# Cross-attention value product of batch 0 split into two query halves with a continuous context-tile ring, and the runtime choice between two matmul forms removed

A Trainium2 kernel in raw Bass, reviewed for correctness before it was run.

## The reference

~~~python
import numpy as np
import jax
import jax.numpy as jnp
def _softmax(x, axis=-1):
    return jax.nn.softmax(x, axis=axis)
def _gelu(x):
    return jax.nn.gelu(x, approximate=True)
def _silu(x):
    return jax.nn.silu(x)
def _sigmoid(x):
    return jax.nn.sigmoid(x)
def _layernorm(x, axis=-1, eps=1e-05):
    m = jnp.mean(x, axis=axis, keepdims=True)
    v = jnp.var(x, axis=axis, keepdims=True)
    return (x - m) / jnp.sqrt(v + eps)
def _scatter_add(tgt, idx, src, axis=0):
    return tgt.at[idx].add(src)
def _segment_sum(src, seg, n):
    return jax.ops.segment_sum(src, seg, n)
kernel_name = 'mk_decoder_postln_d1_seqx_r4_2cb7d6'
def setup_inputs(seed: int=0):
    np.random.seed(seed)
    _w = jnp.asarray
    def _rec_inputs():
        import jax
        import jax.numpy as jnp
        _rk = jax.random.key(seed)
        x = -0.000125 + 0.9999 * jax.random.normal(jax.random.fold_in(_rk, 1), (2, 512, 512), jnp.float32)
        _lenS = 512 - jax.random.randint(jax.random.fold_in(_rk, 7), (2,), 0, max(1, 512 // 4) + 1, jnp.int32)
        _lenS2 = 1024 - jax.random.randint(jax.random.fold_in(_rk, 8), (2,), 0, max(1, 1024 // 4) + 1, jnp.int32)
        _ctx_2048P = jax.random.normal(jax.random.fold_in(_rk, 11), (2, 16, 512), jnp.float32)
        _ctx_2048c = jax.random.dirichlet(jax.random.fold_in(_rk, 511), 0.3 * jnp.ones((16,), jnp.float32), (2, 1024))
        _ctx_2048t = jnp.einsum('bsk,bkd->bsd', _ctx_2048c, _ctx_2048P)
        _ctx_2048t = _ctx_2048t * jax.lax.rsqrt(jnp.mean(jnp.square(_ctx_2048t)) + 1e-12) * 0.953939
        ctx_2048 = 0.00139358 + 0.999369 * (_ctx_2048t + 0.3 * jax.random.normal(jax.random.fold_in(_rk, 611), (2, 1024, 512), jnp.float32))
        return (x, ctx_2048)
    x, ctx_2048 = _rec_inputs()
    def _L0_attn_setup():
        import jax, jax.numpy as jnp
        import numpy as np
        BLOCK = 32
        NUM_HEADS = 16
        HEAD_DIM = 128
        FP4_GRID = jnp.array([0.0, 0.5, 1.0, 1.5, 2.0, 3.0, 4.0, 6.0], dtype=jnp.float32)
        def quantize_to_mxfp4(w, block_size=BLOCK):
            D, F = w.shape
            blocks = w.reshape(D // block_size, block_size, F)
            amax = jnp.max(jnp.abs(blocks), axis=1)
            e = jnp.floor(jnp.log2(jnp.maximum(amax, 1e-12) / 6.0))
            scale = jnp.exp2(e)
            v = blocks / scale[:, None, :]
            idx = jnp.argmin(jnp.abs(jnp.abs(v)[..., None] - FP4_GRID), axis=-1)
            codes = jnp.sign(v) * FP4_GRID[idx]
            return (codes.reshape(D, F).astype(jnp.float32), scale.astype(jnp.float32))
        def _mxfp4_matmul(x, codes, scales, block_size=BLOCK):
            w = codes * jnp.repeat(scales, block_size, axis=0)
            return x @ w
        key = jax.random.key(seed)
        ks = jax.random.split(key, 9)
        B, S, D = (2, 512, 512)
        feat = NUM_HEADS * HEAD_DIM
        x = jax.random.normal(ks[0], (B, S, D), dtype=jnp.float32)
        def make_w(k, din, dout):
            w = jax.random.normal(k, (din, dout), dtype=jnp.float32) * (1.0 / np.sqrt(din))
            return quantize_to_mxfp4(w, BLOCK)
        wq_codes, wq_scales = make_w(ks[1], D, feat)
        wk_codes, wk_scales = make_w(ks[2], D, feat)
        wv_codes, wv_scales = make_w(ks[3], D, feat)
        wo_codes, wo_scales = make_w(ks[4], feat, D)
        bq = jnp.zeros((feat,), jnp.float32)
        bk = jnp.zeros((feat,), jnp.float32)
        bv = jnp.zeros((feat,), jnp.float32)
        bo = jnp.zeros((D,), jnp.float32)
        return {'x': x, 'wq_codes': wq_codes, 'wq_scales': wq_scales, 'bq': bq, 'wk_codes': wk_codes, 'wk_scales': wk_scales, 'bk': bk, 'wv_codes': wv_codes, 'wv_scales': wv_scales, 'bv': bv, 'wo_codes': wo_codes, 'wo_scales': wo_scales, 'bo': bo}
    _L0_attn_all = _L0_attn_setup()
    _L0_attn_in = {k: v for k, v in _L0_attn_all.items() if k in ('wq_codes', 'wq_scales', 'bq', 'wk_codes', 'wk_scales', 'bk', 'wv_codes', 'wv_scales', 'bv', 'wo_codes', 'wo_scales', 'bo')}
    del _L0_attn_all
    def _L0_xattn_setup():
        import jax, jax.numpy as jnp
        import numpy as np
        key = jax.random.key(seed)
        k = jax.random.split(key, 6)
        B, S, D, NKV = (4, 1024, 512, 64)
        inv = D ** (-0.5)
        return {'x': jax.random.normal(k[0], (B, S, D), jnp.float32), 'W_qkv': jax.random.normal(k[1], (3 * D, D), jnp.float32) * inv, 'W_o': jax.random.normal(k[2], (D, D), jnp.float32) * inv, 'beta_q': jnp.array(1.0, jnp.float32), 'beta_k': jnp.array(1.0, jnp.float32), 'gate': jnp.array(0.0, jnp.float32), 'log_tau': jnp.array(0.0, jnp.float32), 'K_mem': jax.random.normal(k[3], (B, NKV, D), jnp.float32), 'V_mem': jax.random.normal(k[4], (B, NKV, D), jnp.float32), 'clip_k': 54}
    _L0_xattn_all = _L0_xattn_setup()
    _L0_xattn_in = {k: v for k, v in _L0_xattn_all.items() if k in ('W_qkv', 'W_o', 'beta_q', 'beta_k', 'gate', 'log_tau')}
    del _L0_xattn_all
    def _L0_ffn_setup():
        import jax, jax.numpy as jnp
        import numpy as np
        HIDDEN = 512
        INTER = 2048
        BATCH, LOCAL_SEQ = (2, 1024)
        key = jax.random.key(seed)
        k1, k2, k3 = jax.random.split(key, 3)
        h_shard = jax.random.normal(k1, (BATCH, LOCAL_SEQ, HIDDEN), dtype=jnp.float32)
        w_gate_up = jax.random.normal(k2, (2 * INTER, HIDDEN), dtype=jnp.float32) * 0.02
        w_down = jax.random.normal(k3, (HIDDEN, INTER), dtype=jnp.float32) * 0.02
        return {'h_shard': h_shard, 'w_gate_up': w_gate_up, 'w_down': w_down}
    _L0_ffn_all = _L0_ffn_setup()
    _L0_ffn_in = {k: v for k, v in _L0_ffn_all.items() if k in ('w_gate_up', 'w_down')}
    del _L0_ffn_all
    return {'x': x, 'ctx_2048': ctx_2048, 'L0_attn_wq_codes': _L0_attn_in['wq_codes'], 'L0_attn_wq_scales': _L0_attn_in['wq_scales'], 'L0_attn_bq': _L0_attn_in['bq'], 'L0_attn_wk_codes': _L0_attn_in['wk_codes'], 'L0_attn_wk_scales': _L0_attn_in['wk_scales'], 'L0_attn_bk': _L0_attn_in['bk'], 'L0_attn_wv_codes': _L0_attn_in['wv_codes'], 'L0_attn_wv_scales': _L0_attn_in['wv_scales'], 'L0_attn_bv': _L0_attn_in['bv'], 'L0_attn_wo_codes': _L0_attn_in['wo_codes'], 'L0_attn_wo_scales': _L0_attn_in['wo_scales'], 'L0_attn_bo': _L0_attn_in['bo'], 'L0_xattn_W_qkv': _L0_xattn_in['W_qkv'], 'L0_xattn_W_o': _L0_xattn_in['W_o'], 'L0_xattn_beta_q': _L0_xattn_in['beta_q'], 'L0_xattn_beta_k': _L0_xattn_in['beta_k'], 'L0_xattn_gate': _L0_xattn_in['gate'], 'L0_xattn_log_tau': _L0_xattn_in['log_tau'], 'L0_ffn_w_gate_up': _L0_ffn_in['w_gate_up'], 'L0_ffn_w_down': _L0_ffn_in['w_down']}
def reference(x, ctx_2048, L0_attn_wq_codes, L0_attn_wq_scales, L0_attn_bq, L0_attn_wk_codes, L0_attn_wk_scales, L0_attn_bk, L0_attn_wv_codes, L0_attn_wv_scales, L0_attn_bv, L0_attn_wo_codes, L0_attn_wo_scales, L0_attn_bo, L0_xattn_W_qkv, L0_xattn_W_o, L0_xattn_beta_q, L0_xattn_beta_k, L0_xattn_gate, L0_xattn_log_tau, L0_ffn_w_gate_up, L0_ffn_w_down):
    import jax
    import jax.numpy as jnp
    def _L0_attn_ref(x, wq_codes, wq_scales, bq, wk_codes, wk_scales, bk, wv_codes, wv_scales, bv, wo_codes, wo_scales, bo):
        import jax, jax.numpy as jnp
        import numpy as np
        BLOCK = 32
        NUM_HEADS = 16
        HEAD_DIM = 128
        FP4_GRID = jnp.array([0.0, 0.5, 1.0, 1.5, 2.0, 3.0, 4.0, 6.0], dtype=jnp.float32)
        def quantize_to_mxfp4(w, block_size=BLOCK):
            D, F = w.shape
            blocks = w.reshape(D // block_size, block_size, F)
            amax = jnp.max(jnp.abs(blocks), axis=1)
            e = jnp.floor(jnp.log2(jnp.maximum(amax, 1e-12) / 6.0))
            scale = jnp.exp2(e)
            v = blocks / scale[:, None, :]
            idx = jnp.argmin(jnp.abs(jnp.abs(v)[..., None] - FP4_GRID), axis=-1)
            codes = jnp.sign(v) * FP4_GRID[idx]
            return (codes.reshape(D, F).astype(jnp.float32), scale.astype(jnp.float32))
        def _mxfp4_matmul(x, codes, scales, block_size=BLOCK):
            w = codes * jnp.repeat(scales, block_size, axis=0)
            return x @ w
        B, S, D = x.shape
        q = _mxfp4_matmul(x, wq_codes, wq_scales) + bq
        k = _mxfp4_matmul(x, wk_codes, wk_scales) + bk
        v = _mxfp4_matmul(x, wv_codes, wv_scales) + bv
        q = q.reshape(B, S, NUM_HEADS, HEAD_DIM)
        k = k.reshape(B, S, NUM_HEADS, HEAD_DIM)
        v = v.reshape(B, S, NUM_HEADS, HEAD_DIM)
        scores = jnp.einsum('bqhd,bkhd->bhqk', q, k) / jnp.sqrt(jnp.float32(HEAD_DIM))
        attn = jax.nn.softmax(scores, axis=-1)
        out = jnp.einsum('bhqk,bkhd->bqhd', attn, v).reshape(B, S, NUM_HEADS * HEAD_DIM)
        return _mxfp4_matmul(out, wo_codes, wo_scales) + bo
    def _L0_xattn_ref(x, W_qkv, W_o, beta_q, beta_k, gate, log_tau, K_mem, V_mem, clip_k):
        import jax, jax.numpy as jnp
        import numpy as np
        D = x.shape[-1]
        scale = D ** (-0.5)
        qkv = x @ W_qkv.T
        Q = qkv[..., :D]
        alpha = jax.nn.sigmoid(gate)
        tau = jnp.exp(log_tau)
        coef = (alpha * beta_q + (1.0 - alpha) * beta_k) * scale * tau
        scores = coef * jnp.einsum('bsd,bnd->bsn', Q, K_mem)
        scores = scores - jnp.max(scores, axis=-1, keepdims=True)
        thr = jax.lax.top_k(scores, clip_k)[0][..., -1:]
        scores = jnp.where(scores < thr, -jnp.inf, scores)
        att = jax.nn.softmax(scores, axis=-1)
        out = jnp.einsum('bsn,bnd->bsd', att, V_mem)
        return out @ W_o.T
    def _L0_ffn_ref(h_shard, w_gate_up, w_down):
        import jax, jax.numpy as jnp
        import numpy as np
        HIDDEN = 512
        INTER = 2048
        BATCH, LOCAL_SEQ = (2, 1024)
        batch, local_seq, hidden = h_shard.shape
        gate_up = jnp.einsum('bsh,oh->bso', h_shard, w_gate_up)
        gate, up = jnp.split(gate_up, 2, axis=-1)
        h = jax.nn.silu(gate) * up
        out = jnp.einsum('bsi,hi->bsh', h, w_down)
        return out
    x = _layernorm(x + _L0_attn_ref(x, L0_attn_wq_codes, L0_attn_wq_scales, L0_attn_bq, L0_attn_wk_codes, L0_attn_wk_scales, L0_attn_bk, L0_attn_wv_codes, L0_attn_wv_scales, L0_attn_bv, L0_attn_wo_codes, L0_attn_wo_scales, L0_attn_bo), axis=-1)
    x = _layernorm(x + _L0_xattn_ref(x, L0_xattn_W_qkv, L0_xattn_W_o, L0_xattn_beta_q, L0_xattn_beta_k, L0_xattn_gate, L0_xattn_log_tau, ctx_2048, ctx_2048, 54), axis=-1)
    x = _layernorm(x + _L0_ffn_ref(x, L0_ffn_w_gate_up, L0_ffn_w_down), axis=-1)
    return x
_drawn_inputs = setup_inputs
def setup_inputs(seed=0):
    import zlib
    import numpy as np
    out = dict(_drawn_inputs(seed))
    spreads = {'L0_attn_bq': (0.0, 0.8),
     'L0_attn_bk': (0.0, 0.8),
     'L0_attn_bv': (0.0, 0.1),
     'L0_attn_bo': (0.0, 0.1)}
    factors = {'L0_attn_wq_scales': 2.869, 'L0_attn_wk_scales': 2.863}
    for name, (base, spread) in spreads.items():
        noise = np.random.default_rng([zlib.crc32(name.encode()), seed]).standard_normal(out[name].shape)
        drawn = base * np.exp(spread * noise) if base else spread * noise
        out[name] = jnp.asarray(drawn.astype(out[name].dtype))
    for name, factor in factors.items():
        out[name] = (out[name] * factor).astype(out[name].dtype)
    return out
~~~

## The kernel before

This version passed the check below.

Parts that the change does not touch are left out, as marked.

~~~python
from contextlib import ExitStack
import concourse.bass as bass
from concourse import mybir
F32 = mybir.dt.float32
F32R = mybir.dt.float32r
BF16 = mybir.dt.bfloat16
ALU = mybir.AluOpType
ACT = mybir.ActivationFunctionType
AX = mybir.AxisListType.X
NB, S, D = 2, 512, 512
NH, HD = 16, 128
SC = float(HD) ** -0.5
NK = 1024
TOPK = 54
NM = 16
EPS = 1e-5
class Queue:
    def __init__(self, sem):
        self.sem = sem
        self.items = []
        self.n = 0
    def add(self, fn, waits, inc):
        if inc:
            self.n += 1
        self.items.append((waits, fn, inc))
        return (self.sem, self.n)
    def emit(self, eng, a=0, b=None, reached=None, exact=False):
        reached = {} if reached is None else reached
        for item in self.items[a:b]:
            for waits, fn, inc in item[exact] if len(item) == 2 else [item]:
                for sem, v in waits:
                    if reached.get(id(sem), 0) < v:
                        reached[id(sem)] = v
                        eng.wait_ge(sem, v)
                if fn is None:
                    continue
                ins = fn(eng)
                if inc:
                    ins.then_inc(self.sem, 1)
        return reached
def flat(ws):
    out = []
    for w in ws:
        if w is None:
            continue
        if isinstance(w, list):
            out += flat(w)
        else:
            out.append(w)
    return out
def decoder_layer(nc, xT, xn, wq, sq, wk, sk, wv, sv, wo, so, bqk, bv, bo,
                  xwq, xwo, ctxT, ctxn, scal, wg, wu, wd, out):
    with ExitStack() as top:
        def sem(name):
            return top.enter_context(nc.semaphore(name))
        pe, act, dve, pool = (Queue(sem(n)) for n in ("s_pe", "s_act", "s_dve", "s_pool"))
        sp = Queue(None)
        def op(q, fn, *waits):
            return q.add(fn, flat(waits), True)
        class Slot:
            def __init__(self, name):
                self.sem = sem(name)
                self.n = 0
            def load(self, dst, src, *waits):
                self.n += 1
                s = self.sem
                sp.add(lambda e: e.dma_start(dst, src).then_inc(s, 16), flat(waits), False)
                return (s, 16 * self.n)
        def mm_weights(outp, pairs, *waits, at={}):
            ws = flat(waits)
            def form(idx):
                return [((ws if i == idx[0] else []) + flat(at.get(i, [])),
                         lambda e, i=i: e.matmul(outp, pairs[i][0], pairs[i][1], start=i == idx[0], stop=i == idx[-1]),
                         i == idx[-1]) for i in idx]
            n = len(pairs)
            pe.n += 1
            pe.items.append((form(range(n)), form([i for i in range(n) if i % 3 != 2])))
            return (pe.sem, pe.n)
        def mm(outp, pairs, *waits, start=True, stop=True, at={}):
            ws = flat(waits)
            k = len(pairs)
            for i, (a, b) in enumerate(pairs):
                st, sp_ = start and i == 0, stop and i == k - 1
                last = i == k - 1
                def f(e, a=a, b=b, st=st, sp_=sp_):
                    return e.matmul(outp, a, b, start=st, stop=sp_)
                tok = pe.add(f, (ws if i == 0 else []) + flat(at.get(i, [])), last)
            return tok
        def three(ah, al, bh, bl):
            return [(al, bh), (ah, bh), (ah, bl)]
        P = [top.enter_context(nc.psum_tensor(f"p{i}", [128, 512], F32)) for i in range(8)]
        def sbt(ctx, name, shape, dt=F32):
            return ctx.enter_context(nc.sbuf_tensor(name, shape, dt))
        acc = sbt(top, "acc", [128, 8, 512])
        ident = sbt(top, "ident", [128, 128])
        bqk_t = sbt(top, "bqk_t", [128, 32])
        bv_t = sbt(top, "bv_t", [128, 16])
        nms = sbt(top, "nms", [128, 4])
        rs = sbt(top, "rs", [128, 4])
        ri = sbt(top, "ri", [128, 4])
        fl = sbt(top, "fl", [128, 32])
        fm = sbt(top, "fm", [128, 1])
        flag = sbt(top, "flag", [1, 1])
        dm = sbt(top, "dm", [128, 1])
        eps_t = sbt(top, "eps_t", [128, 1])
        sc_t = sbt(top, "sc_t", [128, 4])
        cf = sbt(top, "cf", [128, 8])
        st6 = sbt(top, "st6", [128, 8, 6])
        mv = sbt(top, "mv", [128, 8, 2])
        sd = sbt(top, "sd", [128, 8])
        rstd = sbt(top, "rstd", [128, 8])
        m8 = sbt(top, "m8", [128, 2, 8])
        nmx = sbt(top, "nmx", [128, 8])
        rsx = sbt(top, "rsx", [128, 8])
        rix = sbt(top, "rix", [128, 8])
        t_id0 = op(pool, lambda e: e.memset(ident[:, :], 0.0))
        t_id = op(pool, lambda e: e.affine_select(
            out=ident[:, :], in_=ident[:, :], compare_op=ALU.not_equal, fill=1.0, base=0,
            pattern=[[-1, 128]], channel_multiplier=1), t_id0)
        t_eps = op(pool, lambda e: e.memset(eps_t[:, :], EPS))
        R1 = sbt(top, "R1", [128, 3 * 4096], F32R)
        WV = sbt(top, "WV", [128, 2, 4, 512], F32R)
        V = sbt(top, "V", [128, 2, 2, 4, 512], F32R)
        XT = R1[:, 0:8192].rearrange("p (b x k c) -> p b x k c", b=2, x=2, k=4)
        WQK = R1[:, 8192:12288].rearrange("p (s w x k c) -> p s w x k c", s=2, w=2, x=2, k=4)
        RAW = sbt(top, "RAW", [128, 4, 512])
        SCL = sbt(top, "SCL", [128, 4, 512])
        SX0 = sbt(top, "SX0", [128, 1024])
        ph1 = ExitStack()
        WO = sbt(ph1, "WO", [128, 2, 2, 2, 512], F32R)
        QK = sbt(ph1, "QK", [128, 2, 2, 2, 512], F32R)
        OT = sbt(ph1, "OT", [128, 4, 2, 512], F32R)
        PT = sbt(ph1, "PT", [128, 2, 4, 512], F32R)
        PR = sbt(ph1, "PR", [128, 3, 512])
        BO = sbt(ph1, "BO", [128, 512])
        JK = sbt(ph1, "JK", [128, 2, 512], BF16)
# ... lines 137 to 139 left out
        acc_s = Slot("s_acc")
        t_b = misc_s.load(bqk_t[:, :], bqk)
        t_b = misc_s.load(bv_t[:, :], bv)
        t_b = misc_s.load(sc_t[:, :], scal)
        T_BIAS = t_b
        raw_free = [None] * 4
        npiece = [0]
        W = {}
        pend = []
        seen = []
        region = []
        def second_parts():
            assert len(seen) == 32
            t = op(dve, lambda e: e.reduce_sum(fm[:, :], fl[:, :], AX), seen)
            k, ps = fbank()
            t = op(pe, lambda e: e.transpose(ps[0:1, 0:128], fm[:, 0:1], ident[:, :]), t, bank[5 + k], t_id)
            bank[5 + k] = op(dve, lambda e: e.reduce_sum(flag[:, :], ps[0:1, 0:128], AX), t)
            T[("flag",)] = bank[5 + k]
        def piece_a(key, hi, lo, src, ssrc, sview, free, em, el):
            n = npiece[0]
            npiece[0] += 1
            k = n % 4
            td = raw_s[k].load(RAW[:, k, :], src, raw_free[k])
            ts = scl_s[k].load(SCL[:, k, 0:sview], ssrc, raw_free[k])
            raw = RAW[:, k, :]
            if sview == 128:
                rv = raw.rearrange("p (a c) -> p a c", a=4)
                sv_ = SCL[:, k, 0:128].unsqueeze(1).to_broadcast((128, 4, 128))
            else:
                rv, sv_ = raw, SCL[:, k, :]
            tm = op(em, lambda e: e.tensor_tensor(rv, rv, sv_, ALU.mult), td, ts)
            th = op(act, lambda e: e.activation(hi, raw, ACT.Copy), tm, free)
            def b():
                tl = op(el, lambda e: e.tensor_tensor(lo, raw, hi, ALU.subtract), th, free)
                raw_free[k] = tl
                W.setdefault(key, []).extend([th, tl])
                if key[0] == "v" and key[1] < 4 or key[0] == "o" and key[1] < 8:
                    c = len(seen)
                    raw_free[k] = op(act, lambda e: e.activation(raw, lo.bitcast(F32), ACT.Abs,
                                                                 accum_out=fl[:, c:c + 1]), tl)
                    seen.append(raw_free[k])
            pend.append(b)
        def flush():
            while pend:
                pend.pop(0)()
        def prep_qk(j, w, em=None, el=None):
            h, s = j % 16, j % 2
            src, ss = ((wq, sq), (wk, sk))[w]
            hi = WQK[:, s, w, 0].rearrange("p a c -> p (a c)")
            lo = WQK[:, s, w, 1].rearrange("p a c -> p (a c)")
            piece_a(("qk", j, w), hi, lo, src[h], bc8(ss, h), 128, T.get(("proj", j - 2, w)),
                    em or pool, el or pool)
        def bc8(ss, h):
            return ss[:, h * 128:(h + 1) * 128].unsqueeze(1).to_broadcast((16, 8, 128))
        def prep_v(G, kt, em=None, el=None):
            g = G % 4
            ssrc = sv[:, g * 512:(g + 1) * 512].unsqueeze(1).to_broadcast((16, 8, 512))
            piece_a(("v", G), WV[:, 0, kt], WV[:, 1, kt], wv[g, kt], ssrc, 512,
                    T.get(("vproj", G - 1)), em or pool, el or dve)
        def prep_o(j):
            h, s, i = j % 16, (j // 2) % 2, j % 2
            ssrc = so[4 * h:4 * h + 4, :].unsqueeze(1).to_broadcast((4, 32, 512))
            piece_a(("o", j // 2), WO[:, s, i, 0], WO[:, s, i, 1], wo[h], ssrc, 512,
                    T.get(("woproj", j // 2 - 2)), pool, pool)
        T = {}
        bank = [None] * 8
        nf = [0]
        def fbank():
            k = nf[0] % 3
            nf[0] += 1
            return k, P[5 + k][:, :]
        evac = []
        def proj_qk(j, w):
            b, s = j // 16, j % 2
            k, ps = fbank()
            pairs = []
            for kt in range(4):
                pairs += three(WQK[:, s, w, 0, kt], WQK[:, s, w, 1, kt], XT[:, b, 0, kt], XT[:, b, 1, kt])
            xt = T[("xt", b)]
            t = mm(ps, pairs, W[("qk", j, w)], bank[5 + k], at={3 * a: xt[2 * a:2 * a + 2] for a in range(4)})
            T[("proj", j, w)] = t
            bias = bqk_t[:, w * 16 + j % 16:w * 16 + j % 16 + 1]
            hi, lo = QK[:, s, w, 0], QK[:, s, w, 1]
            free = T.get(("S", 4 * (j - 2) + 3))
            th = op(act, lambda e: e.activation(hi, ps, ACT.Identity, bias=bias), t, free, T_BIAS)
            def lo_():
                tl = op(dve, lambda e: e.scalar_tensor_tensor(
                    out=lo, in0=ps, scalar=bias, in1=hi, op0=ALU.add, op1=ALU.subtract), th, free, T_BIAS)
                bank[5 + k] = [th, tl]
                T[("qk", j, w)] = [th, tl]
            evac.append(lo_)
        def proj_v(G, tt):
            b = G // 4
            k, ps = fbank()
            pairs = []
            for kt in range(4):
                c = slice(tt * 128, (tt + 1) * 128)
                pairs += three(XT[:, b, 0, kt, c], XT[:, b, 1, kt, c], WV[:, 0, kt], WV[:, 1, kt])
            wv_ = W[("v", G)]
            t = mm_weights(ps, pairs, T[("xt", b)], bank[5 + k], at={3 * a: wv_[2 * a:2 * a + 2] for a in range(4)})
            if tt == 3:
                T[("vproj", G)] = t
            hi, lo = V[:, G % 2, 0, tt], V[:, G % 2, 1, tt]
            free = T.get(("AV", 4 * (G - 1) - 1))
            th = op(act, lambda e: e.activation(hi, ps, ACT.Copy), t, free)
            def lo_():
                tl = op(dve, lambda e: e.tensor_tensor(lo, ps, hi, ALU.subtract), th, free)
                bank[5 + k] = [th, tl]
                T.setdefault(("v", G), []).extend([th, tl])
            evac.append(lo_)
        def proj_o(p, tt):
            k, ps = fbank()
            pairs = []
            for i in range(2):
                j = 2 * p + i
                c = slice(tt * 128, (tt + 1) * 128)
                pairs += three(OT[:, j % 4, 0, c], OT[:, j % 4, 1, c], WO[:, p % 2, i, 0], WO[:, p % 2, i, 1])
            t = mm_weights(ps, pairs, W[("o", p)], T[("ot", 2 * p)], T[("ot", 2 * p + 1)], bank[5 + k])
            if tt == 3:
                T[("woproj", p)] = t
            a = acc[:, (p // 8) * 4 + tt]
            def add_():
                r = (p // 8) * 4 + tt
                ta = op(dve, lambda e: e.tensor_tensor(a, ps, a, ALU.add), t, T[("acc", r)])
                bank[5 + k] = ta
                T[("acc", r)] = ta
            evac.append(add_)
        def scores(i):
            j, qt = divmod(i, 4)
            s = j % 2
            c = slice(qt * 128, (qt + 1) * 128)
            ps = P[i % 2][:, :]
            T[("S", i)] = mm(ps, three(QK[:, s, 0, 0, c], QK[:, s, 0, 1, c], QK[:, s, 1, 0], QK[:, s, 1, 1]),
                             T[("qk", j, 0)], T[("qk", j, 1)], T.get(("exp", i - 2)))
            m = nms[:, i % 4:i % 4 + 1]
            tm = op(dve, lambda e: e.tensor_scalar(JK[:, i % 2, :], ps, -SC, None, ALU.mult, ALU.min, accum_out=m),
                    T[("S", i)], T.get(("max", i - 2)), T.get(("exp", i - 4)))
            T[("max", i)] = tm
        def softexp(i):
            ps = P[i % 2][:, :]
            m = nms[:, i % 4:i % 4 + 1]
            T[("exp", i)] = op(act, lambda e: e.activation(
                PR[:, i % 3, :], ps, ACT.Exp, bias=m, scale=SC, accum_out=rs[:, i % 4:i % 4 + 1]),
                T[("max", i)], T.get(("T", i - 3)), T.get(("rec", i - 4)))
        def recip(i):
            T[("rec", i)] = op(dve, lambda e: e.reciprocal(ri[:, i % 4:i % 4 + 1], rs[:, i % 4:i % 4 + 1]),
                               T[("exp", i)], T.get(("norm", i - 4)))
        def norm(i):
            p = PR[:, i % 3, :]
            T[("norm", i)] = op(dve, lambda e: e.tensor_scalar(p, p, ri[:, i % 4:i % 4 + 1], None, ALU.mult),
                                T[("rec", i)])
        def transp(i):
            j, qt = divmod(i, 4)
            tp = P[2 + i % 2][:, :]
            free = T.get(("Tev", i - 2))
            for kt in range(4):
                c = slice(kt * 128, (kt + 1) * 128)
# ... lines 297 to 340 left out
        def ln(r):
            a = acc[:, r]
            t1 = op(dve, lambda e: e.bn_stats(st6[:, r, :], a), T[("acc", r)])
            return op(dve, lambda e: e.bn_aggr(mv[:, r, :], st6[:, r, :]), t1)
        def ln_stats(r, st):
            last = st.pop("last", None)
            if r is not None:
# ... lines 348 to 360 left out
        late = {}
        def bank_free(k):
            if k in late:
                late[k]()
# ... lines 365 to 384 left out
        def to_T(r, dst, k, free, into):
# ... lines 386 to 402 left out
            return deferred(k, lo_)
        def piece_s(key, hi, lo, src, free, el=pool):
            n = npiece[0]
            npiece[0] += 1
# ... lines 407 to 415 left out
        XW = WV
        QX = V
        X2T = R1[:, 0:4096].rearrange("p (x k c) -> p x k c", x=2, k=4)
        CT = R1[:, 4096:12288].rearrange("p (k x c) -> p k x c", k=4, x=2)
# ... lines 420 to 437 left out
        NJ = 32
# ... lines 439 to 466 left out
        WX = SCL[:, :, :].rearrange("p (s a) c -> p s (a c)", s=2)
        ph2t = {}
        def sx(n):
            return SX0[:, :] if n % 4 == 0 else ph2t["SX"][:, n % 4 - 1, :]
        def xscores(b, qt):
            n = 4 * b + qt
            if ("s", n) in T:
# ... lines 474 to 492 left out
        def topk(n):
# ... lines 494 to 498 left out
            for r in range(7):
                t = op(dve, lambda e, src=src: e.max(m, src), t, tmr, tn, T.get(("mask", n - 2)))
                if r == 0:
                    tn = op(dve, lambda e: e.tensor_scalar(nmx[:, n:n + 1], m[:, 0:1], -1.0, None, ALU.mult), t)
                yield
                if r < 6:
                    tmr = op(dve, lambda e, src=src: e.match_replace(wk_, m, src, -3.0e38), t,
                             T.get(("TX", n - 2), T_SCL))
                    src = wk_
                    yield
# ... lines 509 to 512 left out
            tk = op(dve, lambda e: e.scalar_tensor_tensor(out=wk_, in0=s, scalar=thr, in1=wk_, op0=ALU.is_ge,
                                                          op1=ALU.mult, accum_out=rsx[:, n:n + 1]), te)
            T[("mask", n)] = tk
            yield
            t = op(dve, lambda e: e.reciprocal(rix[:, n:n + 1], rsx[:, n:n + 1]), tk)
            T[("px", n)] = op(dve, lambda e: e.tensor_scalar(wk_, wk_, rix[:, n:n + 1], None, ALU.mult), t, tk)
            yield
        def transx(n, hf, k):
            qt = n % 4
            c = slice(qt * 128, (qt + 1) * 128)
            tp = P[k][:, :]
            for a in range(4):
                cs = slice(hf * 512 + a * 128, hf * 512 + (a + 1) * 128)
                cd = slice(a * 128, (a + 1) * 128)
                t = pe.add(lambda e, cs=cs, cd=cd: e.transpose(tp[:, cd], WX[:, n % 2, cs], ident[:, :]),
                           flat([T[("px", n)], bank_free(k)]) if a == 0 else [], a == 3)
            tv = tp.rearrange("p (a c) -> p a c", a=4)
            hi, lo = ph2t["PX"][:, 0, 4 * hf:4 * hf + 4, c], ph2t["PX"][:, 1, 4 * hf:4 * hf + 4, c]
            fr = T.get(("avx", n // 4 - 1))
            if n < 2:
                T[("TX", n)] = t
                bank[k], done = split_staged(tv, hi, lo, t, fr, True)
                T.setdefault(("ptx", n // 4), []).extend(done)
                return lambda: None
            th = op(act, lambda e: e.activation(hi, tv, ACT.Copy), t, fr)
            T[("TX", n)] = t
            def lo_():
                tl = op(dve, lambda e: e.tensor_tensor(lo, tv, hi, ALU.subtract), th, fr)
                bank[k] = [th, tl]
                T.setdefault(("ptx", n // 4), []).extend([th, tl])
            return deferred(k, lo_)
        tbank = [4, 5]
        def stream(first):
            for n in range(first, 8, 2):
                if ("s", n) not in T:
                    xscores(n // 4, n % 4)
                yield from topk(n)
                if n >= 4:
                    yield
# ... lines 552 to 554 left out
                yield
                if len(tbank) > 1:
                    lo1 = transx(n, 1, tbank[1])
                    lo0()
                else:
                    lo0()
                    yield
# ... lines 562 to 565 left out
        def topk_all():
            ab = [stream(0), stream(1)]
            for _ in range(3):
                next(ab[0])
                yield
            while ab:
                for g in list(ab)[::-1]:
                    try:
# ... lines 574 to 577 left out
        gen = topk_all()
        def run(k):
            for _ in range(k):
                next(gen, None)
        def until(*key):
            while key not in T:
                next(gen)
        g_, lt, bq_, bk_ = (sc_t[:, i:i + 1] for i in range(4))
        t = op(act, lambda e: e.activation(cf[:, 0:1], g_, ACT.Exp, scale=-1.0), T_BIAS)
        t2 = op(act, lambda e: e.activation(cf[:, 1:2], lt, ACT.Exp))
        t = op(dve, lambda e: e.tensor_scalar(cf[:, 2:3], cf[:, 0:1], 1.0, None, ALU.add), t)
        t = op(dve, lambda e: e.reciprocal(cf[:, 3:4], cf[:, 2:3]), t)
        ta = op(dve, lambda e: e.tensor_scalar(cf[:, 4:5], cf[:, 3:4], -1.0, 1.0, ALU.mult, ALU.add), t)
        tb = op(dve, lambda e: e.tensor_scalar(cf[:, 5:6], cf[:, 3:4], bq_, None, ALU.mult), t)
        t = op(dve, lambda e: e.scalar_tensor_tensor(out=cf[:, 6:7], in0=cf[:, 4:5], scalar=bk_,
                                                     in1=cf[:, 5:6], op0=ALU.mult, op1=ALU.add), ta, tb)
        T_CF = op(dve, lambda e: e.tensor_scalar(cf[:, 7:8], cf[:, 6:7], cf[:, 1:2], float(D) ** -0.5,
                                                 ALU.mult, ALU.mult), t, t2)
        nct = [0]
        for i in range(4 * NJ):
            j, qt = divmod(i, 4)
            if (j, qt) == (16, 0):
                second_parts()
            if (j, qt) == (16, 2):
                pe.add(None, [T[("flag",)]], False)
                region.append(len(pe.items))
            if i + 1 < 4 * NJ:
                recip(i + 1)
            if qt < 2 and j + 1 < NJ:
                proj_qk(j + 1, qt)
            if i + 1 < 4 * NJ:
                norm(i + 1)
            if qt == 3:
                transp(i)
            if qt == 0 and j > 0:
                av(j - 1)
            if qt >= 2 and j >= 2:
                proj_o(j // 2 - 1, 2 * (j % 2) + qt - 2)
            g1 = j // 4 + 1
# ... lines 617 to 623 left out
            if i == 4 * NJ - 1:
                T_SCL = [t for t in raw_free]
                bank[0:2] = [T[("exp", i - 1)], T[("exp", i)]]
                evacs()
                flush()
                xscores(0, 0)
            if i + 2 < 4 * NJ:
                scores(i + 2)
# ... lines 632 to 634 left out
            todo = []
            if j % 4 == 0 and g1 < NJ // 4:
                todo.append(lambda: prep_v(g1, qt))
            if qt in (0, 1) and j + 2 < NJ:
                todo.append(lambda: prep_qk(j + 2, qt))
            if qt == 2 and j < 30:
                todo.append(lambda: prep_o(j))
            if j == 30 and qt < 2:
# ... lines 643 to 654 left out
            if j == 18:
                if qt == 0:
                    t_ln = [ln(r) for r in range(4)]
                elif qt == 1:
                    t_ln = ln_sqrt(0, t_ln)
                else:
                    ln_apply(2 * qt - 4, t_ln)
                    ln_apply(2 * qt - 3, t_ln)
            if j == 19:
                k, _ = fbank()
                to_T(qt, X2T, 5 + k, None, T.setdefault(("x2t", 0), []))()
            if j == 29:
                piece_s(("xw",), XW[:, 0, qt], XW[:, 1, qt], xwq[:, qt], T[("vproj", 7)])
            if 4 * NJ - 5 <= i < 4 * NJ - 1:
                assert len(T[("xw",)]) == 8
                k, _ = fbank()
                q_proj_tile(0, i - 4 * NJ + 5, 5 + k)
            if j >= 30 and j * 4 + qt >= 122:
                for u in range(2) if qt >= 2 or j == 31 else ():
                    n = nct[0]
                    if n < 8:
                        nct[0] += 1
                        kt, c = n // 2, slice((n % 2) * 512, (n % 2 + 1) * 512)
                        piece_s(("ct", 0), CT[:, kt, 0, c], CT[:, kt, 1, c], ctxT[0][:, kt, c],
                                T[("proj", 31, 1)])
                        while len(pend) > 1:
                            pend.pop(0)()
        flush()
        av(NJ - 1)
        run(1)
        evacs()
        st = {}
        for tt in range(4):
            proj_o(NJ // 2 - 1, tt)
            evacs()
            ln_stats(4 + tt, st)
            if tt % 2:
                run(1)
        ln_stats(None, st)
        region.append(len(pe.items))
        ph1.close()
        ends = [(q.sem, q.n) for q in (pe, act, dve, pool)]
        for q in (act, dve, pool):
            q.add(None, ends, False)
        bank[2:4] = [T[("Tev", 4 * NJ - 2)], T[("Tev", 4 * NJ - 1)]]
        bank[4] = T[("ot", NJ - 1)]
        ph2 = ExitStack()
        WF = sbt(ph2, "WF", [128, 4, 2, 512], F32R)
        CN = sbt(ph2, "CN", [128, 2, 2, 512], F32R)
        PX = sbt(ph2, "PX", [128, 2, 8, 512], F32R)
        SX = sbt(ph2, "SX", [128, 3, 1024])
        SG = sbt(ph2, "SG", [128, 2, 512])
        ph2t.update(SX=SX, PX=PX)
        OX = X2T
        stage["buf"] = SG
        WD = R1[:, 4096:7168].rearrange("p (s x c) -> p s x c", s=3, x=2)
        X3T = V[:, 0]
        HH = R1[:, 7168:9216].rearrange("p (s x c) -> p s x c", s=2, x=2)
        out_s = Slot("s_out")
        def split(hi, lo, src, free, el=pool):
            k = npiece[0] % 4
            npiece[0] += 1
            td = raw_s[k].load(RAW[:, k, :], src, raw_free[k])
            raw = RAW[:, k, :]
            th = op(act, lambda e: e.activation(hi, raw, ACT.Copy), td, free)
            tl = op(el, lambda e: e.tensor_tensor(lo, raw, hi, ALU.subtract), th, free)
            raw_free[k] = tl
            return [th, tl]
        def load_ct(b, free, weave):
            r = []
            for kt in range(4):
                for hf in range(2):
                    c = slice(hf * 512, (hf + 1) * 512)
                    r += split(CT[:, kt, 0, c], CT[:, kt, 1, c], ctxT[b][:, kt, c], free)
                    weave()
            T[("ct", b)] = r
        cn_free = [None] * 2
        def load_cn(b, kt):
            k = kt % 2
            T[("cn", b, kt)] = split(CN[:, k, 0], CN[:, k, 1], ctxn[b, kt], cn_free[k])
        def avx(b, w_o, between, weave):
            for kt in range(8):
                for m in range(4):
                    c = slice(m * 128, (m + 1) * 128)
                    t = mm(P[m][:, :], three(CN[:, kt % 2, 0, c], CN[:, kt % 2, 1, c], PX[:, 0, kt], PX[:, 1, kt]),
                           T[("cn", b, kt)], T[("ptx", b)], bank_free(m) if kt == 0 else None,
                           start=kt == 0, stop=kt == 7)
                    if kt == 7:
                        T[("avm", m)] = t
                cn_free[kt % 2] = t
                if kt + 2 < 8:
                    load_cn(b, kt + 2)
                weave()
            T[("avx", b)] = t
            ot = []
            for m in range(4):
                hi, lo, ps = OX[:, 0, m], OX[:, 1, m], P[m][:, :]
                fr = T.get(("ox_free",))
                th = op(act, lambda e, hi=hi, ps=ps: e.activation(hi, ps, ACT.Copy), T[("avm", m)], fr)
                tl = op(dve, lambda e, hi=hi, lo=lo, ps=ps: e.tensor_tensor(lo, ps, hi, ALU.subtract), th, fr)
                bank[m] = [th, tl]
                ot += [th, tl]
            op(act, lambda e: e.activation(dm[:, 0:1], eps_t[:, 0:1], ACT.Sqrt), t_eps, T.get(("dm",)))
            T[("dm",)] = (act.sem, act.n)
            between()
            st = {}
            for tt in range(4):
                r = 4 * b + tt
                k = 4 + tt % 4
                ps = P[k][:, :]
                c = slice(tt * 128, (tt + 1) * 128)
                pairs = []
                for m in range(4):
                    pairs += three(OX[:, 0, m, c], OX[:, 1, m, c], XW[:, 0, m], XW[:, 1, m])
                t = mm(ps, pairs, w_o, ot, bank_free(k))
                a = acc[:, r]
                ta = op(dve, lambda e, a=a, ps=ps: e.tensor_tensor(a, ps, a, ALU.add), t, T[("acc", r)])
                bank[k] = ta
                T[("acc", r)] = ta
                ln_stats(r, st)
            T[("ox_free",)] = t
            ln_stats(None, st)
            tn = ln_sqrt(b, st["t"])
            T[("x3", b)] = []
            los = []
            for i in range(4):
                ln_apply(4 * b + i, tn)
                los.append(to_T(4 * b + i, X3T, 4 + i, [T.get(("x3_free",)), T[("sx", 0)]], T[("x3", b)]))
                if i == 2:
                    los.pop(0)()
            for f in los:
                f()
            op(act, lambda e: e.activation(dm[:, 0:1], eps_t[:, 0:1], ACT.Silu), t_eps, T[("dm",)])
            T[("dm",)] = (act.sem, act.n)
        outs = []
        def store():
# ... lines 791 to 795 left out
        def load_gu(n):
            m, s = n % NM, n % 2
            T[("gu", n)] = [split(WF[:, 2 * s + i, 0], WF[:, 2 * s + i, 1], src, gu_free[s])
                            for i, src in enumerate((wg[m], wu[m]))]
        def load_wd(n):
            T[("wd", n)] = split(WD[:, n % 3, 0], WD[:, n % 3, 1], wd[n % NM], [wd_free[n % 3], T[("sx", 1)]])
        def ffn(b, weave):
            x3 = T[("x3", b)]
            def gu(n):
                m, s = n % NM, n % 2
                tg = []
                for i in range(2):
                    k = 4 + (2 * n + i) % 3
                    ps = P[k][:, :]
                    pairs = []
                    for kt in range(4):
                        c = slice(kt * 128, (kt + 1) * 128)
                        pairs += three(WF[:, 2 * s + i, 0, c], WF[:, 2 * s + i, 1, c], X3T[:, 0, kt], X3T[:, 1, kt])
                    tg.append((mm(ps, pairs, T[("gu", n)][i], x3, bank_free(k)), ps, k))
                (t0, g, kg), (t1, u, ku) = tg
# ... lines 816 to 849 left out
            op(act, lambda e: e.activation(dm[:, 0:1], eps_t[:, 0:1], ACT.Sqrt), t_eps, T[("dm",)])
            T[("dm",)] = (act.sem, act.n)
            st = {}
            for tt in range(4):
                r = 4 * b + tt
                a, ps = acc[:, r], P[tt][:, :]
                ta = op(dve, lambda e, a=a, ps=ps: e.tensor_tensor(a, ps, a, ALU.add), T[("dn", tt)], T[("acc", r)])
                bank[tt] = ta
                T[("acc", r)] = ta
                ln_stats(r, st)
            ln_stats(None, st)
            tn = ln_sqrt(b, st["t"])
            for r in range(4 * b, 4 * b + 4):
                ln_apply(r, tn)
                outs.append(r)
        tn = ln_sqrt(1, st["t"])
        for r in range(4, 8):
            ln_apply(r, tn)
        xscores(0, 1)
        run(3)
        T[("x2t", 1)] = []
        for i in range(4):
            to_T(4 + i, X2T, 4 + i, T[("qlast", 0)], T[("x2t", 1)])
        run(3)
        for m in range(4):
            q_proj_tile(1, m, 6 + m % 2)
            run(2)
        T[("ox_free",)] = T[("qlast", 1)]
        xscores(0, 2)
        until("te", 0)
        xscores(0, 3)
        until("te", 1)
        load_ct(1, T[("sx", 0)], lambda: run(1))
        xscores(1, 0)
        w_o = []
        for kt in range(4):
            w_o += split(XW[:, 0, kt], XW[:, 1, kt], xwo[:, kt], T[("qlast", 1)])
            run(2)
        load_cn(0, 0)
        run(1)
        load_cn(0, 1)
        until("mask", 1)
        xscores(1, 1)
        run(4)
        load_gu(0)
        run(2)
        load_gu(1)
        until("mask", 2)
        xscores(1, 2)
        while len(T.get(("ptx", 0), [])) < 16:
            run(1)
        tbank[:] = [7]
        avx(0, w_o, lambda: xscores(1, 3), lambda: run(2))
        load_wd(0)
        load_wd(1)
        load_wd(2)
        load_cn(1, 0)
        load_cn(1, 1)
        ffn(0, lambda m: run(5))
        run(1000)
        avx(1, w_o, lambda: None, lambda: None)
        store()
        ffn(1, lambda m: None)
        store()
        done = T[("out",)]
        sp.add(None, [done], False)
        ph2.close()
        block = top.enter_context(nc.Block())
        @block.sync
        def _(e):
            sp.emit(e)
        @block.tensor
        def _(e):
            r = pe.emit(e, 0, region[0])
            with e.register("second") as reg:
                e.reg_load(reg, flag[0:1, 0:1].bitcast(mybir.dt.int32))
                with e.If_ne(reg, 0):
                    pe.emit(e, region[0], region[1], dict(r), True)
                with e.Else():
                    r = pe.emit(e, region[0], region[1], r)
            pe.emit(e, region[1], None, r)
        @block.vector
        def _(e):
            dve.emit(e)
        @block.scalar
        def _(e):
            act.emit(e)
        @block.gpsimd
        def _(e):
            pool.emit(e)
def kernel(**inputs):
    import numpy as np
    import concourse.bacc as bacc
    from concourse import mybir as mb
    from concourse.bass_utils import run_bass_kernel_spmd
    a = {k: np.asarray(v) for k, v in inputs.items()}
    def qk(w):
        return w.reshape(16, 4, 8, 16, 128).transpose(3, 0, 2, 1, 4).reshape(16, 128, 512)
# ... lines 948 to 953 left out
    arrays = {
# ... lines 955 to 964 left out
        "xwq": rows(a["L0_xattn_W_qkv"][:512].T), "xwo": rows(a["L0_xattn_W_o"].T),
        "ctxT": ctx.reshape(2, 1024, 4, 128).transpose(0, 3, 2, 1), "ctxn": ctx.reshape(2, 8, 128, 512),
        "scal": np.broadcast_to(np.stack([a["L0_xattn_gate"], a["L0_xattn_log_tau"], a["L0_xattn_beta_q"],
                                          a["L0_xattn_beta_k"]]).reshape(1, 4), (128, 4)),
# ... lines 969 to 973 left out
    for name, v in arrays.items():
        v = np.ascontiguousarray(v)
        sent["in_" + name] = v
        args[name] = nc.dram_tensor("in_" + name, v.shape, mb.dt.from_np(v.dtype), kind="ExternalInput").ap()
    args["out"] = nc.dram_tensor("out_x", (8, 128, 512), mb.dt.float32, kind="ExternalOutput").ap()
# ... lines 979 to 982 left out
~~~

## The change

The version drops the run-time test of whether the V and O weights have a non-zero low part, so `proj_v` and `proj_o` always issue the full three-term float32r product through `mm`. For batch 0 it splits `avx` by query tiles. Tiles 0–1 start as soon as their probabilities are transposed, while the top-k of tiles 2–3 is still running. The context rows stream through the two-slot `CN` buffer under one running index, batch 0 being read twice, and the layer norm after the cross-attention moves into `ln2`.

~~~diff
--- before.py
+++ after.py
@@ -23,22 +23,20 @@
         if inc:
             self.n += 1
         self.items.append((waits, fn, inc))
         return (self.sem, self.n)
-    def emit(self, eng, a=0, b=None, reached=None, exact=False):
-        reached = {} if reached is None else reached
-        for item in self.items[a:b]:
-            for waits, fn, inc in item[exact] if len(item) == 2 else [item]:
-                for sem, v in waits:
-                    if reached.get(id(sem), 0) < v:
-                        reached[id(sem)] = v
-                        eng.wait_ge(sem, v)
-                if fn is None:
-                    continue
-                ins = fn(eng)
-                if inc:
-                    ins.then_inc(self.sem, 1)
-        return reached
+    def emit(self, eng):
+        reached = {}
+        for waits, fn, inc in self.items:
+            for sem, v in waits:
+                if reached.get(id(sem), 0) < v:
+                    reached[id(sem)] = v
+                    eng.wait_ge(sem, v)
+            if fn is None:
+                continue
+            ins = fn(eng)
+            if inc:
+                ins.then_inc(self.sem, 1)
 def flat(ws):
     out = []
     for w in ws:
         if w is None:
@@ -65,18 +63,8 @@
                 self.n += 1
                 s = self.sem
                 sp.add(lambda e: e.dma_start(dst, src).then_inc(s, 16), flat(waits), False)
                 return (s, 16 * self.n)
-        def mm_weights(outp, pairs, *waits, at={}):
-            ws = flat(waits)
-            def form(idx):
-                return [((ws if i == idx[0] else []) + flat(at.get(i, [])),
-                         lambda e, i=i: e.matmul(outp, pairs[i][0], pairs[i][1], start=i == idx[0], stop=i == idx[-1]),
-                         i == idx[-1]) for i in idx]
-            n = len(pairs)
-            pe.n += 1
-            pe.items.append((form(range(n)), form([i for i in range(n) if i % 3 != 2])))
-            return (pe.sem, pe.n)
         def mm(outp, pairs, *waits, start=True, stop=True, at={}):
             ws = flat(waits)
             k = len(pairs)
             for i, (a, b) in enumerate(pairs):
@@ -97,11 +85,8 @@
         bv_t = sbt(top, "bv_t", [128, 16])
         nms = sbt(top, "nms", [128, 4])
         rs = sbt(top, "rs", [128, 4])
         ri = sbt(top, "ri", [128, 4])
-        fl = sbt(top, "fl", [128, 32])
-        fm = sbt(top, "fm", [128, 1])
-        flag = sbt(top, "flag", [1, 1])
         dm = sbt(top, "dm", [128, 1])
         eps_t = sbt(top, "eps_t", [128, 1])
         sc_t = sbt(top, "sc_t", [128, 4])
         cf = sbt(top, "cf", [128, 8])
@@ -145,17 +130,8 @@
         raw_free = [None] * 4
         npiece = [0]
         W = {}
         pend = []
-        seen = []
-        region = []
-        def second_parts():
-            assert len(seen) == 32
-            t = op(dve, lambda e: e.reduce_sum(fm[:, :], fl[:, :], AX), seen)
-            k, ps = fbank()
-            t = op(pe, lambda e: e.transpose(ps[0:1, 0:128], fm[:, 0:1], ident[:, :]), t, bank[5 + k], t_id)
-            bank[5 + k] = op(dve, lambda e: e.reduce_sum(flag[:, :], ps[0:1, 0:128], AX), t)
-            T[("flag",)] = bank[5 + k]
         def piece_a(key, hi, lo, src, ssrc, sview, free, em, el):
             n = npiece[0]
             npiece[0] += 1
             k = n % 4
@@ -172,13 +148,8 @@
             def b():
                 tl = op(el, lambda e: e.tensor_tensor(lo, raw, hi, ALU.subtract), th, free)
                 raw_free[k] = tl
                 W.setdefault(key, []).extend([th, tl])
-                if key[0] == "v" and key[1] < 4 or key[0] == "o" and key[1] < 8:
-                    c = len(seen)
-                    raw_free[k] = op(act, lambda e: e.activation(raw, lo.bitcast(F32), ACT.Abs,
-                                                                 accum_out=fl[:, c:c + 1]), tl)
-                    seen.append(raw_free[k])
             pend.append(b)
         def flush():
             while pend:
                 pend.pop(0)()
@@ -235,9 +206,9 @@
             for kt in range(4):
                 c = slice(tt * 128, (tt + 1) * 128)
                 pairs += three(XT[:, b, 0, kt, c], XT[:, b, 1, kt, c], WV[:, 0, kt], WV[:, 1, kt])
             wv_ = W[("v", G)]
-            t = mm_weights(ps, pairs, T[("xt", b)], bank[5 + k], at={3 * a: wv_[2 * a:2 * a + 2] for a in range(4)})
+            t = mm(ps, pairs, T[("xt", b)], bank[5 + k], at={3 * a: wv_[2 * a:2 * a + 2] for a in range(4)})
             if tt == 3:
                 T[("vproj", G)] = t
             hi, lo = V[:, G % 2, 0, tt], V[:, G % 2, 1, tt]
             free = T.get(("AV", 4 * (G - 1) - 1))
@@ -253,9 +224,9 @@
             for i in range(2):
                 j = 2 * p + i
                 c = slice(tt * 128, (tt + 1) * 128)
                 pairs += three(OT[:, j % 4, 0, c], OT[:, j % 4, 1, c], WO[:, p % 2, i, 0], WO[:, p % 2, i, 1])
-            t = mm_weights(ps, pairs, W[("o", p)], T[("ot", 2 * p)], T[("ot", 2 * p + 1)], bank[5 + k])
+            t = mm(ps, pairs, W[("o", p)], T[("ot", 2 * p)], T[("ot", 2 * p + 1)], bank[5 + k])
             if tt == 3:
                 T[("woproj", p)] = t
             a = acc[:, (p // 8) * 4 + tt]
             def add_():
@@ -531,16 +502,16 @@
             fr = T.get(("avx", n // 4 - 1))
             if n < 2:
                 T[("TX", n)] = t
                 bank[k], done = split_staged(tv, hi, lo, t, fr, True)
-                T.setdefault(("ptx", n // 4), []).extend(done)
+                T.setdefault(("ptx", n), []).extend(done)
                 return lambda: None
             th = op(act, lambda e: e.activation(hi, tv, ACT.Copy), t, fr)
             T[("TX", n)] = t
             def lo_():
                 tl = op(dve, lambda e: e.tensor_tensor(lo, tv, hi, ALU.subtract), th, fr)
                 bank[k] = [th, tl]
-                T.setdefault(("ptx", n // 4), []).extend([th, tl])
+                T.setdefault(("ptx", n), []).extend([th, tl])
             return deferred(k, lo_)
         tbank = [4, 5]
         def stream(first):
             for n in range(first, 8, 2):
@@ -595,13 +566,8 @@
                                                  ALU.mult, ALU.mult), t, t2)
         nct = [0]
         for i in range(4 * NJ):
             j, qt = divmod(i, 4)
-            if (j, qt) == (16, 0):
-                second_parts()
-            if (j, qt) == (16, 2):
-                pe.add(None, [T[("flag",)]], False)
-                region.append(len(pe.items))
             if i + 1 < 4 * NJ:
                 recip(i + 1)
             if qt < 2 and j + 1 < NJ:
                 proj_qk(j + 1, qt)
@@ -690,9 +656,8 @@
             ln_stats(4 + tt, st)
             if tt % 2:
                 run(1)
         ln_stats(None, st)
-        region.append(len(pe.items))
         ph1.close()
         ends = [(q.sem, q.n) for q in (pe, act, dve, pool)]
         for q in (act, dve, pool):
             q.add(None, ends, False)
@@ -728,38 +693,44 @@
                     r += split(CT[:, kt, 0, c], CT[:, kt, 1, c], ctxT[b][:, kt, c], free)
                     weave()
             T[("ct", b)] = r
         cn_free = [None] * 2
-        def load_cn(b, kt):
-            k = kt % 2
-            T[("cn", b, kt)] = split(CN[:, k, 0], CN[:, k, 1], ctxn[b, kt], cn_free[k])
-        def avx(b, w_o, between, weave):
+        cn_n = [0]
+        def load_cn():
+            n = cn_n[0]
+            cn_n[0] += 1
+            if n < 24:
+                T[("cn", n)] = split(CN[:, n % 2, 0], CN[:, n % 2, 1], ctxn[n // 16, n % 8], cn_free[n % 2])
+        lnst = {}
+        def avx(b, first, q0, q1, w_o, between, weave):
+            qs = slice(q0 * 128, q1 * 128)
+            px = [T[("ptx", 4 * b + q)] for q in range(q0, q1)]
+            assert all(len(p) == 4 for p in px)
             for kt in range(8):
+                n = first + kt
                 for m in range(4):
                     c = slice(m * 128, (m + 1) * 128)
-                    t = mm(P[m][:, :], three(CN[:, kt % 2, 0, c], CN[:, kt % 2, 1, c], PX[:, 0, kt], PX[:, 1, kt]),
-                           T[("cn", b, kt)], T[("ptx", b)], bank_free(m) if kt == 0 else None,
-                           start=kt == 0, stop=kt == 7)
+                    t = mm(P[m][:, qs], three(CN[:, n % 2, 0, c], CN[:, n % 2, 1, c], PX[:, 0, kt, qs], PX[:, 1, kt, qs]),
+                           T[("cn", n)], px, bank_free(m) if kt == 0 else None, start=kt == 0, stop=kt == 7)
                     if kt == 7:
                         T[("avm", m)] = t
-                cn_free[kt % 2] = t
-                if kt + 2 < 8:
-                    load_cn(b, kt + 2)
+                cn_free[n % 2] = t
+                load_cn()
                 weave()
             T[("avx", b)] = t
             ot = []
             for m in range(4):
-                hi, lo, ps = OX[:, 0, m], OX[:, 1, m], P[m][:, :]
+                hi, lo, ps = OX[:, 0, m, qs], OX[:, 1, m, qs], P[m][:, qs]
                 fr = T.get(("ox_free",))
                 th = op(act, lambda e, hi=hi, ps=ps: e.activation(hi, ps, ACT.Copy), T[("avm", m)], fr)
                 tl = op(dve, lambda e, hi=hi, lo=lo, ps=ps: e.tensor_tensor(lo, ps, hi, ALU.subtract), th, fr)
                 bank[m] = [th, tl]
                 ot += [th, tl]
-            op(act, lambda e: e.activation(dm[:, 0:1], eps_t[:, 0:1], ACT.Sqrt), t_eps, T.get(("dm",)))
-            T[("dm",)] = (act.sem, act.n)
+            if q1 == 4:
+                op(act, lambda e: e.activation(dm[:, 0:1], eps_t[:, 0:1], ACT.Sqrt), t_eps, T.get(("dm",)))
+                T[("dm",)] = (act.sem, act.n)
             between()
-            st = {}
-            for tt in range(4):
+            for tt in range(q0, q1):
                 r = 4 * b + tt
                 k = 4 + tt % 4
                 ps = P[k][:, :]
                 c = slice(tt * 128, (tt + 1) * 128)
@@ -770,11 +741,15 @@
                 a = acc[:, r]
                 ta = op(dve, lambda e, a=a, ps=ps: e.tensor_tensor(a, ps, a, ALU.add), t, T[("acc", r)])
                 bank[k] = ta
                 T[("acc", r)] = ta
-                ln_stats(r, st)
-            T[("ox_free",)] = t
-            ln_stats(None, st)
+                ln_stats(r, lnst)
+            T[("ox_last",)] = t
+        def ln2(b):
+            T[("ox_free",)] = T[("ox_last",)]
+            ln_stats(None, lnst)
+            st = dict(lnst)
+            lnst.clear()
             tn = ln_sqrt(b, st["t"])
             T[("x3", b)] = []
             los = []
             for i in range(4):
@@ -884,31 +859,32 @@
         w_o = []
         for kt in range(4):
             w_o += split(XW[:, 0, kt], XW[:, 1, kt], xwo[:, kt], T[("qlast", 1)])
             run(2)
-        load_cn(0, 0)
+        load_cn()
         run(1)
-        load_cn(0, 1)
+        load_cn()
         until("mask", 1)
         xscores(1, 1)
-        run(4)
+        while len(T.get(("ptx", 1), [])) < 4:
+            run(1)
+        avx(0, 0, 0, 2, w_o, lambda: run(3), lambda: run(1))
         load_gu(0)
-        run(2)
         load_gu(1)
         until("mask", 2)
         xscores(1, 2)
-        while len(T.get(("ptx", 0), [])) < 16:
+        while len(T.get(("ptx", 3), [])) < 4:
             run(1)
         tbank[:] = [7]
-        avx(0, w_o, lambda: xscores(1, 3), lambda: run(2))
+        avx(0, 8, 2, 4, w_o, lambda: xscores(1, 3), lambda: run(2))
+        ln2(0)
         load_wd(0)
         load_wd(1)
         load_wd(2)
-        load_cn(1, 0)
-        load_cn(1, 1)
         ffn(0, lambda m: run(5))
         run(1000)
-        avx(1, w_o, lambda: None, lambda: None)
+        avx(1, 16, 0, 4, w_o, lambda: None, lambda: None)
+        ln2(1)
         store()
         ffn(1, lambda m: None)
         store()
         done = T[("out",)]
@@ -919,16 +895,9 @@
         def _(e):
             sp.emit(e)
         @block.tensor
         def _(e):
-            r = pe.emit(e, 0, region[0])
-            with e.register("second") as reg:
-                e.reg_load(reg, flag[0:1, 0:1].bitcast(mybir.dt.int32))
-                with e.If_ne(reg, 0):
-                    pe.emit(e, region[0], region[1], dict(r), True)
-                with e.Else():
-                    r = pe.emit(e, region[0], region[1], r)
-            pe.emit(e, region[1], None, r)
+            pe.emit(e)
         @block.vector
         def _(e):
             dve.emit(e)
         @block.scalar
~~~

## The check

The check is the build for the chip, then a run in the instruction-level simulator with its race detector on. The run must end, and the outputs must be finite and agree with the reference within bounds. The ways it can end:

A. it passes
B. a data race: two accesses to the same memory (SBUF, PSUM or DRAM) that nothing orders, a PSUM bank conflict among them
C. a semaphore race: a wait that different increments can meet, or an increment or clear that is not ordered with a wait and can change what the wait sees
D. deadlock or hang: instructions wait on each other for ever, whether the build finds the cycle, the simulator stops, or the run times out
E. NaN or inf turns up in an output or on the way
F. wrong values: finite, but they differ from the reference by more than the check allows
G. a read of memory that was never written or still holds another tile's data, or an access out of bounds
H. the build refuses the kernel: no space, an operand or instruction that the hardware rules do not allow, or a check of the builder such as low-precision accumulation
I. the chip stops the program with an error

## The review, before the run

**CN ring.** `load_cn` numbers its loads 0..23 and reads `ctxn[n // 16, n % 8]`. Loads 0–7 and 8–15 are therefore batch 0, and 16–23 are batch 1.
- Two loads precede the first `avx`, and each `kt` issues one more after `cn_free[n % 2] = t`. After n=7 load 9 is out, after n=15 load 17, and after n=21 load 23. The guard `n < 24` stops the rest.
- Every `T[("cn", n)]` exists before use. Load n+2 waits for the last matmul that reads slot n%2.

**PX and the per-tile keys.** The old loop needed 16 entries for tiles 0–3, and tiles 2–3 add 2 per half. `split_staged` must therefore give 2 per half for tiles 0–1, so the assert of 4 per tile holds.
- `stream(0)` has a head start of three steps, so waiting for tile 1 (or 3) implies tile 0 (or 2). For tile 2, `bank_free(5)` inside `transx(3, 1, 5)` would also force its deferred low part, were it still pending.
- The first half reads `PX[:, x, kt, 0:256]` only, which tiles 0–1 write completely over both `hf`.

**`T[("avx", 0)]` is now set twice.** This is the place of least trust. `transx` for n>=4 takes it as its WAR token, and after the first half it covers only columns 0:256.
- Between `ptx 3` completing and the second assignment there are 8 × `run(2)` = 16 steps, about 8 per stream.
- `topk` alone yields 13 times in its max/replace rounds, so n=4 does not reach `transx` there.
- If it did, n=4 and n=5 write columns 0:256, which only the first half reads. Tiles 6–7 come far later.

**PSUM banks 0–3.** Each half opens one group per bank with `start=kt == 0` and waits for `bank_free(m)`.
- `bank[m] = [th, tl]` orders the ACT and DVE evacuation before the next use. Clearing the bank's bits in the second half is harmless because the first half is already evacuated.
- The first half's weave is 8 steps plus 3, on n=2 and 3. Scores for n=0..5 are already made, so no `xscores` lands in an open group.

**Banks 4 and 5.** The first half projects into 4 and 5 while `tbank` is still `[4, 5]`. Both users go through `bank_free` and leave `bank[k]` behind, so they are serialised. The move to bank 7 happens after tile 3's transposes, as before.

**OX.** The halves write disjoint columns under the same `ox_free` (`qlast` of batch 1). `ox_free` advances in `ln2`, after the second half, so batch 1 waits for the last output projection. Each half's projection waits for its own `ot`.

**Layer norm.** `lnst` carries the pending row across the halves, and `ln_stats(None, lnst)` closes it. `dict(lnst)` keeps the token list after `clear()`. The residual add waits for `t` and `T[("acc", r)]`.

**Removed branch.** `mm` takes the same `at` waits and counts one increment, as `mm_weights` did. Without the Abs pass, `raw_free[k] = tl` still follows every reader of RAW and SCL. `second_parts` used one `fbank()`, so the rotation shifts by one after j=16. Users take banks in sequence with tokens, so the phase does not matter.

**Deadlock.** Every wait names a token of an operation already added, and each queue is emitted in that order, so the generation order is a valid execution. `load_wd` still follows `xscores(1, 3)`, which supplies `("sx", 1)`.

**Build and numerics.** A 256-column float32r matmul at column 256 stays in one 2 KiB bank, as the Trainium skill's page "PSUM — Partial Sum Buffer" requires. SBUF use shrinks. The V and O scales are powers of two, so their low parts should be zero and the extra terms add nothing. The products per query column are unchanged.

What stays open is in the unseen lines: the return of `split_staged`, and a possible leftover use of an old key.

A 0.90, B 0.04, C 0.005, D 0.01, E 0.005, F 0.015, G 0.01, H 0.01, I 0.005

Forecast: A

## The result

The version passed the check.

## Which parts matter

Each of these was run through the same check:

- the change without its part at lines 27 to 103 (from `def emit(self, eng, a=0, b=None, reached=None, exact=False):`) of the kernel before: passed the check

## Why

The version passed. One run with a part left out is shown: keeping the old code at lines 27 to 103 (the longer `emit`, `mm_weights`, the `fl`, `fm` and `flag` tiles) also passed. By the code, the longer `emit` still runs, but without its options and on three-part items it does what the short one does; the rest is dead once `proj_v`, `proj_o`, `piece_a` and the tensor block no longer use it and `second_parts` is removed. So this run says nothing about the split of `avx`. The rest is explained from the code. Every slip named below is not run.

**Context ring.** `n = first + kt` with `first` 0, 8 and 16 keeps the parity of `kt`, so reader and loader agree on slot `n % 2`. Two loads come before the first call and one follows each of the 24 trips. The indices run to 25, and `if n < 24` drops the last two. `ctxn[n // 16, n % 8]` gives batch 0 twice and then batch 1. `cn_free[n % 2] = t` stands before `load_cn()`, so load n+2 waits for the last matmul that reads the slot. With those two lines swapped, the load would carry an older token and could overwrite rows still being read.

**Probabilities.** `px` collects `T[("ptx", 4 * b + q)]` for the tiles of the half only, and `assert all(len(p) == 4 for p in px)` runs while the kernel is generated. The build passed, so all three calls saw full lists. Under the old per-batch key, a count of entries would not say which tiles had arrived.

**`T[("avx", 0)]` set twice.** After the first half, the token covers columns 0:256 of `PX`. Tiles 4 and 5 write exactly those columns, so the early token is enough for them. Tiles 6 and 7 write columns 256:512, which the second half reads. Tile 6 comes after the whole of tile 4 in its stream. Two `topk` runs alone show 15 yields each, at least 30 steps less the three-step head start of `stream(0)`, against 16 steps woven into the second half. Many more woven steps would let tile 6 take the first half's token and overwrite `PX` under its reader.

**PSUM banks 0–3.** The second half opens its group with `start=kt == 0` in the bank that held the first half. The Trainium skill (PSUM — Partial Sum Buffer) says this clears the written bits of the whole bank in those quadrants, while the data stay. Here `bank[m] = [th, tl]` and `bank_free(m) if kt == 0` put both evacuations before that start. Two halves open in one bank at once would have lost partial sums.

**OX.** The halves write disjoint columns. After its first value, `T[("qlast", 1)]`, the token for the next user advances in `ln2`, by `T[("ox_free",)] = T[("ox_last",)]`, after the second half. Batch 1 therefore waits for the last projection that reads `OX`.

**Layer norm.** `lnst` is shared by both halves and closed once in `ln2`. `dict(lnst)` is taken before `lnst.clear()`, so `st["t"]` survives.

**Numbers.** Only the Q and K scales get a factor. The V and O weights stay FP4 codes times powers of two, so their low parts should be zero. The third product then adds zero, and the old and new forms agree.

The evidence does not settle how much margin each of these orders has, nor the content of the lines left out (`split_staged`, `deferred`, part of `topk_all`). No run without the `avx` split is shown.

## On a chip

A simulator pass does not show the accuracy of the float32r products on the chip; nothing shown measures it. The PSUM page states that two engines on one bank and quadrant at the same time raise an error. By the code, in the evacuation of banks 0–3 in `avx` the VectorE read of a bank waits for the ScalarE read (`th`), and the next use of the bank waits for both, so that hazard looks closed there, but no chip run is shown.

## The review in hindsight

The forecast was right. What decided it was following each token that changed meaning: the `CN` index over 24 trips, `bank[m]` between the two halves, `ox_free` moved into `ln2`, and above all the `("avx", 0)` key that is now assigned twice.

One step was weaker than it read. "16 steps, about 8 per stream" depends on where `topk_all` yields, and part of that loop is left out above. If one step advances both streams, it is 16 per stream, and tile 4 may reach `transx` before the second assignment. The fallback two lines further on carries the argument: tiles 4 and 5 write only columns that the first half alone reads. "Tiles 6–7 come far later" needed a number. Two `topk` runs show at least 30 yields in one stream; less the three-step head start, that still exceeds 16 under either reading.

Arguing the `ptx` counts was needed: the `assert` runs during generation and turns a wrong count into a failed build, but it does not show beforehand that the counts hold.

## What to carry to other kernels

When one pass over a buffer is split in two, look for every token key that both passes now assign, and ask which bytes each value covers and which later writer takes it. A start in a PSUM bank clears the written bits of the whole bank in its quadrants, so two column halves on the same quadrants that each open with a start must not be accumulating in one bank at the same time: check that the first is finished before the second starts, and that its evacuation is ordered against the second's matmuls. For a ring under a running index, count loads against trips to the end and check that the free token is stored before the next load is issued.
